# A change to a kernel

A Trainium2 kernel in raw Bass. Each change is traced through the code before it is run; then its result is given, and at the end why.

## The kernel

This version passes the check below. Parts that the changes do not touch are left out, as marked.

~~~python
import concourse.bass as bass
from concourse import mybir
from contextlib import ExitStack
P = 128
GROUP = 16
HIDDEN = 32
KERNELS = 4
CHUNKS = 7
RING = 2 * CHUNKS
BANKS = 7
X_SCALE = 256.0
W_TOP = 2.0 ** 15
GN_EPS = 1e-5
BN_EPS = 1e-5
def columns(ct):
# ... lines 16 to 18 left out
    at, where = 0, {}
    for name, n in sizes:
        where[name] = (at, at + n)
        at += n
    return where, at
class Turn:
    def __init__(self, engine, i):
        self.engine, self.i, self.known = engine, i, {}
    def at(self, per_turn, c):
        if isinstance(self.i, int):
            return self.i * per_turn + c
        if per_turn not in self.known:
            self.known[per_turn] = self.engine.snap(self.i * per_turn)
        return self.known[per_turn] + c
def build(nc, x, wt, par, out):
    f32, f16 = mybir.dt.float32, mybir.dt.float16
    ALU, ACT, AX = mybir.AluOpType, mybir.ActivationFunctionType, mybir.AxisListType
    B, C, HW = x.shape
    CT = C // P
    COLS = HW // CHUNKS
    TURNS = B // 2
    HEADS = 2 * CT + KERNELS
    where, n_par = columns(CT)
    x_d = x.rearrange("b (t p) n -> b p t n", p=P)
    out_d = out.rearrange("b (t p) n -> b p t n", p=P)
    ctx = ExitStack()
    with ctx:
        def sb(name, shape, dt=f32):
            return ctx.enter_context(nc.sbuf_tensor(name, shape, dt))
        def sem(name):
            return ctx.enter_context(nc.semaphore(name))
        xs = sb("x_ring", [P, RING, CT, COLS])
        xn = sb("x_norm", [P, 2, CT, COLS])
        xhi = sb("x_hi", [P, 2, CT, COLS], f16)
        xlo = sb("x_lo", [P, 2, CT, COLS], f16)
        y = sb("y", [P, 2, CT, COLS])
        w = sb("weight", [P, KERNELS, CT, C])
        mix = sb("mixed_weight", [P, CT, C])
        whi = sb("w_hi", [P, 2, CT, C], f16)
        wlo = sb("w_lo", [P, 2, CT, C], f16)
        pa = sb("params", [P, n_par])
        ones = sb("ones", [P, P])
        bst = sb("chunk_stats", [P, 2, CT, CHUNKS, 6])
# ... lines 62 to 74 left out
        tmp = sb("newton", [P, CT])
        rstd = sb("rstd", [P, CT])
        nscale = sb("norm_scale", [P, 2, CT])
        nbias = sb("norm_bias", [P, 2, CT])
        pooled = sb("pooled", [P, CT])
        fcp = sb("fc_pooled", [P, CT, HIDDEN])
        fcs = sb("fc_sums", [P, HIDDEN])
        hid = sb("hidden", [P, HIDDEN])
        prod = sb("head_products", [P, HEADS, HIDDEN])
        z = sb("logits", [P, HEADS])
        kmax = sb("kernel_max", [P, 1])
        ez = sb("exp_logits", [P, HEADS])
        sig = sb("sigmoids", [P, 2 * CT])
        ksum = sb("kernel_sum", [P, 1])
        katt = sb("kernel_att", [P, KERNELS])
        catt = sb("channel_att_scaled", [P, CT])
        oscale = sb("out_scale", [P, 2, CT])
        V36 = CT + HIDDEN
        v_all = sb("bn_vars", [P, V36])
        ln_all = sb("bn_ln", [P, V36])
        r_all = sb("bn_guess", [P, V36])
        t_all = sb("bn_newton", [P, V36])
        rs_all = sb("bn_rstd", [P, V36])
# ... lines 98 to 104 stand in the diff
        wscale = sb("weight_scale", [P, 1])
        unscale = sb("weight_unscale", [P, 1])
        acc = [ctx.enter_context(nc.psum_tensor(f"product_{k}", [P, 512], f32)) for k in range(BANKS)]
# ... lines 108 to 118 stand in the diff
        stats_done = sem("stats_done")
        wsum_ready = sem("wsum_ready")
        catt_ready = sem("catt_ready")
        first_w_ready = sem("first_w_ready")
        wtop_ready = sem("wtop_ready")
        const_ready = sem("const_ready")
        means_ready = sem("means_ready")
        mv_clear = sem("mv_clear")
        var_ready = sem("var_ready")
        norm_ready = sem("norm_ready")
        pooled_ready = sem("pooled_ready")
        logits_ready = sem("logits_ready")
        att_ready = sem("att_ready")
        mix_ready = sem("mix_ready")
        first_mix_ready = sem("first_mix_ready")
        wlo_ready = sem("wlo_ready")
        lo_ready = sem("lo_ready")
        add_done = sem("add_done")
        ln_ready = sem("ln_ready")
        guess_ready = sem("guess_ready")
        exp_ready = sem("exp_ready")
        mix0_ready = sem("mix0_ready")
        whi_ready = sem("whi_ready")
        abs_done = sem("abs_done")
        first_whi_ready = sem("first_whi_ready")
# ... lines 144 to 187 stand in the diff
                if t == CT - 1:
                    ins.then_inc(xn_ready, 1)
# ... lines 190 to 200 stand in the diff
            def guess(turn, b):
                act.wait_ge(var_ready, turn.at(2, b + 1))
                nc.scalar.activation(ln[:, :], ve[:, :], ACT.Ln).then_inc(ln_ready, 1)
                act.wait_ge(ln_ready, turn.at(2, b + 2))
                nc.scalar.activation(r0[:, :], ln[:, :], ACT.Exp, scale=-0.5).then_inc(guess_ready, 1)
            def exponentials(turn, b):
                act.wait_ge(logits_ready, turn.at(2, b + 1))
                nc.scalar.activation(ez[:, :], z[:, :], ACT.Exp, scale=-1.0).then_inc(exp_ready, 1)
            def first_mix(turn, b):
                act.wait_ge(att_ready, turn.at(2, b + 1))
                if b or not isinstance(turn.i, int):
                    act.wait_ge(wlo_ready, turn.at(2, b))
                nc.scalar.activation(mix[:, :, :], w[:, 0], ACT.Copy, scale=katt[:, 0:1]).then_inc(mix0_ready, 1)
            def split_weight(turn, b):
                act.wait_ge(mix_ready, turn.at(2, b))
# ... lines 216 to 271 stand in the diff
        def _(dve):
            done = [0]
            def step(ins):
                done[0] += 1
                ins.then_inc(order, 1)
            def after(turn):
                dve.wait_ge(order, turn.at(2 * STEPS, done[0]))
            STEPS = 31 + CT
            def stats(turn, f, t):
                if t == 0:
                    dve.wait_ge(chunk_in[f % RING], turn.at(16, 16 * (f // RING + 1)))
                ins = nc.vector.bn_stats(bst[:, f // CHUNKS % 2, t, f % CHUNKS], xs[:, f % RING, t])
                if t == CT - 1:
                    ins.then_inc(stats_done, 1)
            def split(turn, f):
                dve.wait_ge(hi_ready, turn.at(RING, f + 1))
                nc.vector.tensor_tensor(xlo[:, f % 2], xn[:, f % 2], xhi[:, f % 2], ALU.subtract).then_inc(lo_ready, 1)
            def add(turn, s, half):
                dve.wait_ge(evac_done, turn.at(4 * RING, BANKS + 4 * s + 2 * half + 2))
                two = slice(2 * half, 2 * half + 2)
                nc.vector.tensor_tensor(xs[:, s, two], xs[:, s, two], y[:, s % 2, two], ALU.add).then_inc(add_done, 1)
            def newton(turn, r, guess_, v, t):
                step(nc.vector.tensor_tensor(t, guess_, guess_, ALU.mult))
                after(turn)
                step(nc.vector.tensor_tensor(t, t, v, ALU.mult))
                after(turn)
                step(nc.vector.tensor_scalar(t, t, -0.5, 1.5, ALU.mult, ALU.add))
                after(turn)
                step(nc.vector.tensor_tensor(r, guess_, t, ALU.mult))
                after(turn)
            def stats_complete(turn, b):
                dve.wait_ge(stats_done, turn.at(RING, CHUNKS * (b + 1)))
            def channel_means(turn, b):
                for t in range(CT):
                    ins = nc.vector.bn_aggr(mv[:, t], bst[:, b % 2, t].rearrange("p c k -> p (c k)"))
                ins.then_inc(means_ready, 1)
            def halves(tile):
                return tile.rearrange("p (g c) -> p g c", c=GROUP)
            def group_mean(turn, b):
                dve.wait_ge(means_ready, turn.at(2, b + 1))
                step(nc.vector.transpose(turned[:, :], mv[:, :, :].rearrange("p t k -> p (t k)")))
                after(turn)
                step(nc.vector.reduce_sum(group_sum[:, 0], halves(turned[:, :]), AX.X))
                after(turn)
                step(nc.vector.tensor_scalar(back[:, 0], group_sum[:, 0].unsqueeze(2).to_broadcast([P, SQ // GROUP, GROUP]),
                                             1.0 / GROUP, None, ALU.mult))
                after(turn)
            def group_var(turn, b):
                step(nc.vector.tensor_tensor(away[:, :], turned[:, :], back[:, 0].rearrange("p g c -> p (g c)"), ALU.subtract))
                after(turn)
                step(nc.vector.tensor_tensor(spread[:, :], away[:, :], away[:, :], ALU.mult))
# ... lines 323 to 331 left out
                nc.vector.scalar_tensor_tensor(out=ve[:, :], in0=grouped[:, 0, 0:CT, 1], scalar=GN_EPS,
                                               in1=grouped[:, 1, 0:CT, 0], op0=ALU.add,
                                               op1=ALU.add).then_inc(var_ready, 1)
                step(nc.vector.tensor_tensor(dev[:, :], mv[:, 0:CT, 0], grouped[:, 0, 0:CT, 0], ALU.subtract))
                step(nc.vector.tensor_copy(gm[:, :], grouped[:, 0, 0:CT, 0]))
            def norms(turn, b):
                u = b % 2
                dve.wait_ge(guess_ready, turn.at(2, b + 2))
# ... lines 340 to 343 left out
                nc.vector.scalar_tensor_tensor(out=nbias[:, u], in0=gm[:, :], scalar=-1.0, in1=nscale[:, u],
                                               op0=ALU.mult, op1=ALU.mult).then_inc(norm_ready, 1)
# ... lines 346 to 348 left out
                nc.vector.tensor_reduce(fcs[:, :], fcp[:, :, :].rearrange("p t a -> p a t"), AX.X,
                                        ALU.add).then_inc(pooled_ready, 1)
            def logits(turn, b):
                dve.wait_ge(hid_done, turn.at(2, b + 1))
# ... lines 353 to 355 left out
                after(turn)
                step(nc.vector.tensor_tensor(hid[:, :], hid[:, :], p_("abn_b"), ALU.add))
                after(turn)
                step(nc.vector.scalar_tensor_tensor(out=prod[:, :, :],
                                                    in0=hid[:, :].unsqueeze(1).to_broadcast([P, HEADS, HIDDEN]),
                                                    scalar=0.0, in1=p_("heads").rearrange("p (j a) -> p j a", a=HIDDEN),
                                                    op0=ALU.max, op1=ALU.mult))
                after(turn)
                step(nc.vector.tensor_reduce(z[:, :], prod[:, :, :], AX.X, ALU.add))
                after(turn)
                step(nc.vector.tensor_tensor(z[:, :], z[:, :], p_("head_bias"), ALU.add))
                after(turn)
                step(nc.vector.reduce_max(kmax[:, :], z[:, 2 * CT:HEADS], AX.X))
                after(turn)
                nc.vector.tensor_scalar(z[:, 2 * CT:HEADS], z[:, 2 * CT:HEADS], kmax[:, 0:1], -1.0,
                                        ALU.subtract, ALU.mult).then_inc(logits_ready, 1)
            def attentions(turn, b):
                dve.wait_ge(exp_ready, turn.at(2, b + 1))
                step(nc.vector.tensor_scalar(sig[:, :], ez[:, 0:2 * CT], 1.0, None, ALU.add))
                step(nc.vector.reduce_sum(ksum[:, :], ez[:, 2 * CT:HEADS], AX.X))
                after(turn)
                step(nc.vector.reciprocal(sig[:, :], sig[:, :]))
                step(nc.vector.reciprocal(ksum[:, :], ksum[:, :]))
                after(turn)
                nc.vector.tensor_scalar(katt[:, :], ez[:, 2 * CT:HEADS], ksum[:, 0:1], None,
                                        ALU.mult).then_inc(att_ready, 1)
            def scaled_attentions(turn, b):
                after(turn)
                step(nc.vector.tensor_tensor(oscale[:, b % 2], sig[:, CT:2 * CT], inv[:, :], ALU.mult))
                return nc.vector.tensor_scalar(catt[:, :], sig[:, 0:CT], wscale[:, 0:1], None, ALU.mult)
            def mix_kernel(turn, b, k):
                if k == 1:
                    dve.wait_ge(att_ready, turn.at(2, b + 1))
                    dve.wait_ge(mix0_ready, turn.at(2, b + 1))
                else:
                    after(turn)
                ins = nc.vector.scalar_tensor_tensor(out=mix[:, :, :], in0=w[:, k], scalar=katt[:, k:k + 1],
                                                     in1=mix[:, :, :], op0=ALU.mult, op1=ALU.add)
                if k == KERNELS - 1:
                    ins.then_inc(mix_ready, 1)
                else:
                    step(ins)
            def split_weight(turn, b, t):
                if t == 0:
                    dve.wait_ge(mix_ready, turn.at(2, b))
                dve.wait_ge(whi_ready, turn.at(2 * CT, CT * b + t + 1))
                ins = nc.vector.scalar_tensor_tensor(out=wlo[:, b % 2, t], in0=mix[:, t], scalar=catt[:, t:t + 1],
                                                     in1=whi[:, b % 2, t], op0=ALU.mult, op1=ALU.subtract)
                if t == CT - 1:
                    ins.then_inc(wlo_ready, 1)
# ... lines 406 to 425 stand in the diff
            stats_complete(start, 0)
# ... lines 427 to 483 stand in the diff
            step(nc.vector.reciprocal(wscale[:, :], wall[:, :]))
            step(nc.vector.tensor_scalar(unscale[:, :], wall[:, :], 1.0 / (W_TOP * X_SCALE), None, ALU.mult))
            after(start)
# ... lines 487 to 499 stand in the diff
                near, far = CHUNKS * (u + 1), CHUNKS * (u + 2)
# ... lines 501 to 549 stand in the diff
                pe.wait_ge(pooled_ready, turn.at(2, b + 1))
                nc.tensor.matmul(hid_p, ones[:, :], fcs[:, :], start=True, stop=True).then_inc(hid_done, 1)
            start = Turn(pe, 0)
            pe.wait_ge(params_in, 16)
            pe.wait_ge(const_ready, 1)
            hidden(start, 0)
            pe.wait_ge(wsum_ready, 1)
            nc.tensor.matmul(top_row, wsum1[:, 0:1], p_("ident"), start=True, stop=True).then_inc(top_moved, 1)
            pe.wait_ge(wtop_ready, 1)
            nc.tensor.matmul(top_all, ones[0:1, :], wtop[0:1, 0:1], start=True, stop=True).then_inc(top_moved, 1)
            def product(turn, s, o):
                k = 4 * s + o
                u = s // CHUNKS
                if o == 0:
# ... lines 564 to 571 stand in the diff
                for t in range(CT):
                    hi, lo = xhi[:, s % 2, t], xlo[:, s % 2, t]
                    nc.tensor.matmul(bank, whi[:, u, t, cols], hi, start=(t == 0), stop=False)
# ... lines 575 to 590 stand in the diff
           L0_conv_fl_w, L0_conv_fl_b, L0_conv_kn_w, L0_conv_kn_b, L0_conv_weight, L0_conv_bn_g, L0_conv_bn_b,
           L0_conv_bn_m, L0_conv_bn_v):
    import numpy as np
    import concourse.bacc as bacc
    from concourse.bass_utils import run_bass_kernel_spmd
    x = np.asarray(x)
    B, C, H, W = x.shape
    CT = C // P
    where, n_par = columns(CT)
    f = np.float32
    par = np.zeros((P, n_par), f)
    def put(name, a):
        a = np.asarray(a)
        lo, hi = where[name]
        par[:, lo:hi] = a.reshape(-1, hi - lo)
    def by_channel(a):
        a = np.asarray(a)
        return np.swapaxes(a.reshape(CT, P, *a.shape[1:]), 0, 1)
# ... lines 609 to 620 left out
    wt = np.ascontiguousarray(np.asarray(L0_conv_weight).reshape(KERNELS, C, CT, P).transpose(3, 0, 2, 1))
    nc = bacc.Bacc("TRN2", target_bir_lowering=False, num_devices=1)
    arrays = {"x": np.ascontiguousarray(x.reshape(B, C, H * W)), "wt": wt, "par": par}
    args = [nc.dram_tensor(n, a.shape, mybir.dt.from_np(a.dtype), kind="ExternalInput").ap() for n, a in arrays.items()]
    out = nc.dram_tensor("out", (B, C, H * W), mybir.dt.float32, kind="ExternalOutput").ap()
    build(nc, *args, out)
    r = run_bass_kernel_spmd(nc, [arrays], core_ids=[0])
    return r.results[0]["out"].reshape(B, C, H, W)
~~~

## The check

Each version is built for the chip and then run in the instruction-level simulator with its race detector on. The run must end, and the outputs must be finite and agree with the reference within bounds. A version can fail by a data race, a semaphore race, a deadlock, NaN or inf, wrong values, a read of memory that it has not written, or a refusal by the build. The simulator fills memory that was never written with NaN and refuses most reads of bytes that still belong to an earlier tile.

## Change 1, to the kernel above

~~~diff
--- before.py
+++ after.py
@@ -98,7 +98,7 @@
         inv = sb("bn_scale", [P, CT])
         arow = sb("abn_scale", [P, HIDDEN])
         obias = sb("out_bias", [P, CT])
-        wsum = sb("weight_abs_sums", [P, KERNELS])
+        wsum = sb("weight_abs_sums", [P, 2 * KERNELS])
         wsum1 = sb("weight_abs_sum", [P, 1])
         wtop = sb("weight_top", [1, 1])
         wall = sb("weight_top_all", [P, 1])
@@ -108,11 +108,15 @@
         small = ctx.enter_context(nc.psum_tensor("small", [P, 512], f32))
         hid_p = small[:, 256:256 + HIDDEN]
         top_row, top_all = small[0:1, 64:64 + P], small[:, 200:201]
-        y_free = y[:, :, :, :].rearrange("p a t n -> p (a t n)")[:, 0:CT * C]
+        HALF_W = CT // 2 * C
+        y_free = y[:, :, :, :].rearrange("p a t n -> p (a t n)")
+        xhi0 = whi[:, 1].rearrange("p t c -> p (t c)")[:, 0:CT * COLS].rearrange("p (t n) -> p t n", t=CT)
+        xlo0 = wlo[:, 1].rearrange("p t c -> p (t c)")[:, 0:CT * COLS].rearrange("p (t n) -> p t n", t=CT)
+        xn0 = y[:, 1]
         def p_(name):
             return pa[:, where[name][0]:where[name][1]]
         params_in = sem("params_in")
-        weight_in = [sem(f"weight_in_{k}") for k in range(KERNELS)]
+        weight_in = [sem(f"weight_in_{j}") for j in range(2 * KERNELS)]
         chunk_in = [sem(f"chunk_in_{k}") for k in range(RING)]
         chunk_out = [sem(f"chunk_out_{k}") for k in range(RING)]
         order = sem("vector_order")
@@ -144,44 +148,68 @@
         xn_ready = sem("xn_ready")
         hi_ready = sem("hi_ready")
         evac_done = sem("evac_done")
+        bn_order = sem("bn_order")
+        bn_vars_ready = sem("bn_vars_ready")
+        bn_guess_ready = sem("bn_guess_ready")
+        bn_ready = sem("bn_ready")
+        xn0_ready = sem("xn0_ready")
+        first_hi_ready = sem("first_hi_ready")
+        first_mix0_ready = sem("first_mix0_ready")
+        half_in = [sem(f"half_in_{h}") for h in range(2)]
+        tail_biased = sem("tail_biased")
+        tail_done = [sem(f"tail_done_{t}") for t in range(CT)]
+        tail_out = [sem(f"tail_out_{t}") for t in range(CT)]
         mm_done = sem("mm_done")
         top_moved = sem("top_moved")
         hid_done = sem("hid_done")
         block = ctx.enter_context(nc.Block())
         NORM_AHEAD, SPLIT_AHEAD = 2, 1
+        EARLY_ADDS = 6
         @block.sync
         def _(sp):
             def load(b, slot):
                 n = slot % CHUNKS
                 sp.dma_start(xs[:, slot], x_d[b, :, :, n * COLS:(n + 1) * COLS]).then_inc(chunk_in[slot], 16)
-            sp.dma_start(pa[:, :], par).then_inc(params_in, 16)
             for slot in range(RING):
-                if slot == CHUNKS + 2:
-                    for k in range(KERNELS):
-                        sp.dma_start(w[:, k], wt[:, k]).then_inc(weight_in[k], 16)
+                if slot == CHUNKS:
+                    sp.dma_start(pa[:, :], par).then_inc(params_in, 16)
+                    for j in range(2 * KERNELS):
+                        k, half = divmod(j, 2)
+                        two = slice(half * CT // 2, (half + 1) * CT // 2)
+                        sp.dma_start(w[:, k, two], wt[:, k, two]).then_inc(weight_in[j], 16)
                 load(slot // CHUNKS, slot)
-            def body(i, last):
+            def body(i, last, first=False):
                 turn = Turn(sp, i)
-                for s in range(RING):
+                for s in range(RING - 1 if last else RING):
                     n = s % CHUNKS
                     b = 2 * i + s // CHUNKS
-                    sp.wait_ge(add_done, turn.at(2 * RING, 4 + 2 * (s + 1)))
+                    if first and s < EARLY_ADDS:
+                        for h in range(2):
+                            sp.wait_ge(half_in[h], 16 * (s + 1))
+                    else:
+                        sp.wait_ge(add_done, turn.at(2 * RING, 4 + 2 * (s + 1)))
                     sp.dma_start(out_d[b, :, :, n * COLS:(n + 1) * COLS], xs[:, s]).then_inc(chunk_out[s], 16)
                     if not last:
                         sp.wait_ge(chunk_out[s], turn.at(16, 16))
                         load(b + 2, s)
-            with sp.Fori(0, TURNS - 1) as i:
+            body(0, False, True)
+            with sp.Fori(1, TURNS - 1) as i:
                 body(i, False)
             body(TURNS - 1, True)
+            for t in range(CT):
+                sp.wait_ge(tail_done[t], 1)
+                sp.dma_start(out_d[B - 1, :, t, (CHUNKS - 1) * COLS:], xs[:, RING - 1, t]).then_inc(tail_out[t], 16)
             for s in range(RING):
-                sp.wait_ge(chunk_out[s], 16 * TURNS)
+                sp.wait_ge(chunk_out[s], 16 * (TURNS if s < RING - 1 else TURNS - 1))
+            for t in range(CT):
+                sp.wait_ge(tail_out[t], 16)
         @block.scalar
         def _(act):
-            def norm(turn, f, t):
+            def norm(turn, f, t, fresh=False):
                 u = f // CHUNKS % 2
                 if t == 0:
                     act.wait_ge(norm_ready, turn.at(2, f // CHUNKS + 1))
-                    if f >= 2 or not isinstance(turn.i, int):
+                    if not fresh:
                         act.wait_ge(lo_ready, turn.at(RING, f - 1))
                 ins = nc.scalar.activation(xn[:, f % 2, t], xs[:, f % RING, t], ACT.Identity,
                                            bias=nbias[:, u, t:t + 1], scale=nscale[:, u, t:t + 1])
@@ -190,11 +218,14 @@
             def split(turn, f):
                 act.wait_ge(xn_ready, turn.at(RING, f + 1))
                 nc.scalar.activation(xhi[:, f % 2], xn[:, f % 2], ACT.Copy).then_inc(hi_ready, 1)
-            def evacuate(turn, s, t):
+            def evacuate(turn, s, t, first):
                 k = 4 * s + t
                 u = s // CHUNKS
                 act.wait_ge(mm_done, turn.at(4 * RING, k + 1))
-                if t % 2 == 0:
+                if first and s < 2 + EARLY_ADDS:
+                    if s >= 2 and t % 2 == 0:
+                        act.wait_ge(half_in[t // 2], 16 * (s - 1))
+                elif t % 2 == 0:
                     act.wait_ge(add_done, turn.at(2 * RING, 2 * s + t // 2 + 1))
                 nc.scalar.activation(y[:, s % 2, t], acc[k % BANKS][:, 0:COLS], ACT.Identity,
                                      bias=obias[:, t:t + 1], scale=oscale[:, u, t:t + 1]).then_inc(evac_done, 1)
@@ -216,56 +247,104 @@
                 for t in range(CT):
                     nc.scalar.activation(whi[:, b % 2, t], mix[:, t], ACT.Copy,
                                          scale=catt[:, t:t + 1]).then_inc(whi_ready, 1)
+            def top(j):
+                k, half = divmod(j, 2)
+                two = slice(half * CT // 2, (half + 1) * CT // 2)
+                act.wait_ge(weight_in[j], 16)
+                if j > 2:
+                    act.wait_ge(abs_done, j - 2)
+                room = y_free[:, j % 3 * HALF_W:(j % 3 + 1) * HALF_W].rearrange("p (t n) -> p t n", n=C)
+                nc.scalar.activation(room, w[:, k, two], ACT.Abs, accum_out=wsum[:, j:j + 1]).then_inc(abs_done, 1)
+            def first_hi(s, t):
+                if s == 0 and t == 0:
+                    act.wait_ge(norm_ready, 1)
+                nc.scalar.activation(xhi0[:, t] if s == 0 else xhi[:, 1, t], xs[:, s, t], ACT.Identity,
+                                     bias=nbias[:, 0, t:t + 1], scale=nscale[:, 0, t:t + 1]).then_inc(first_hi_ready, 1)
+            def mix_first(o):
+                cols = slice(o * P, (o + 1) * P)
+                if o == 1:
+                    act.wait_ge(att_ready, 1)
+                nc.scalar.activation(mix[:, :, cols], w[:, 0, :, cols], ACT.Copy,
+                                     scale=katt[:, 0:1]).then_inc(first_mix0_ready, 1)
+            def weight_hi(o):
+                cols = slice(o * P, (o + 1) * P)
+                if o == 0:
+                    act.wait_ge(catt_ready, 1)
+                act.wait_ge(first_mix_ready, o + 1)
+                for t in range(CT):
+                    nc.scalar.activation(whi[:, 0, t, cols], mix[:, t, cols], ACT.Copy,
+                                         scale=catt[:, t:t + 1]).then_inc(first_whi_ready, 1)
             act.preload_act_table_set("natural_log_exp_and_others")
             act.sem_inc(evac_done, BANKS)
+            act.sem_inc(ln_ready, 1)
+            act.sem_inc(guess_ready, 1)
+            act.sem_inc(whi_ready, CT)
+            act.sem_inc(mix0_ready, 1)
+            act.sem_inc(xn_ready, 1)
+            act.sem_inc(hi_ready, 2)
             start = Turn(act, 0)
-            act.wait_ge(const_ready, 2)
-            nc.scalar.activation(ln_all[:, :], v_all[:, :], ACT.Ln).then_inc(ln_ready, 1)
-            act.wait_ge(ln_ready, 1)
-            nc.scalar.activation(r_all[:, :], ln_all[:, :], ACT.Exp, scale=-0.5).then_inc(guess_ready, 1)
+            act.wait_ge(bn_vars_ready, 1)
+            nc.scalar.activation(ln_all[:, :], v_all[:, :], ACT.Ln).then_inc(bn_guess_ready, 1)
+            act.wait_ge(bn_guess_ready, 1)
+            nc.scalar.activation(r_all[:, :], ln_all[:, :], ACT.Exp, scale=-0.5).then_inc(bn_guess_ready, 1)
+            top(0)
+            top(1)
             guess(start, 0)
+            for j in range(2, 6):
+                top(j)
+            first_hi(0, 0)
+            exponentials(start, 0)
+            top(6)
+            top(7)
+            for t in range(1, CT):
+                first_hi(0, t)
+            mix_first(1)
+            weight_hi(0)
+            mix_first(2)
+            first_hi(1, 0)
+            first_hi(1, 1)
+            weight_hi(1)
+            first_hi(1, 2)
+            first_hi(1, 3)
+            mix_first(3)
+            weight_hi(2)
+            norm(start, 1, 0, True)
+            norm(start, 1, 1, True)
+            weight_hi(3)
+            norm(start, 1, 2, True)
+            norm(start, 1, 3, True)
             for t in range(CT):
-                norm(start, 0, t)
-            split(start, 0)
-            for k in range(KERNELS):
-                act.wait_ge(weight_in[k], 16)
-                if k:
-                    act.wait_ge(abs_done, k)
-                nc.scalar.activation(y_free, w[:, k], ACT.Abs, accum_out=wsum[:, k:k + 1]).then_inc(abs_done, 1)
-                if k == 0:
-                    exponentials(start, 0)
-                if k == 1:
-                    first_mix(start, 0)
-            for t in range(CT):
-                norm(start, 1, t)
-            act.wait_ge(catt_ready, 1)
-            for o in range(CT):
-                cols = slice(o * P, (o + 1) * P)
-                act.wait_ge(first_mix_ready, o + 1)
-                for t in range(CT):
-                    ins = nc.scalar.activation(whi[:, 0, t, cols], mix[:, t, cols], ACT.Copy, scale=catt[:, t:t + 1])
-                    ins.then_inc(whi_ready if o == 0 else first_whi_ready, 1)
-            def body(i, last):
+                norm(start, 2, t, True)
+            split(start, 2)
+            def body(i, last, first=False):
                 turn = Turn(act, i)
+                early = {"guess": (3, 3), "exp": (4, 2), "mix": (4, 2), "split": (5, 3)}
+                usual = {"guess": (3, 0), "exp": (4, 0), "mix": (4, 1), "split": (5, 2)}
                 for s in range(RING):
                     n, b = s % CHUNKS, s // CHUNKS + 1
                     prepare = not (last and b == 2)
+                    at = early if first and b == 1 else usual
                     for t in range(CT):
-                        if t == 0 and not (last and s + SPLIT_AHEAD >= RING):
+                        if t == 0 and not (first and s < 2) and not (last and s + SPLIT_AHEAD >= RING):
                             split(turn, s + SPLIT_AHEAD)
-                        evacuate(turn, s, t)
-                        if not (last and s + NORM_AHEAD >= RING):
+                        if not (last and s == RING - 1):
+                            evacuate(turn, s, t, first)
+                        if last and s == RING - 2:
+                            nc.scalar.activation(xs[:, s + 1, t], xs[:, s + 1, t], ACT.Identity,
+                                                 bias=obias[:, t:t + 1]).then_inc(tail_biased, 1)
+                        if not (first and s == 0) and not (last and s + NORM_AHEAD >= RING):
                             norm(turn, s + NORM_AHEAD, t)
                         if prepare:
-                            if (n, t) == (3, 0):
+                            if (n, t) == at["guess"]:
                                 guess(turn, b)
-                            if (n, t) == (4, 0):
+                            if (n, t) == at["exp"]:
                                 exponentials(turn, b)
-                            if (n, t) == (4, 1):
+                            if (n, t) == at["mix"]:
                                 first_mix(turn, b)
-                            if (n, t) == (5, 2):
+                            if (n, t) == at["split"]:
                                 split_weight(turn, b)
-            with act.Fori(0, TURNS - 1) as i:
+            body(0, False, True)
+            with act.Fori(1, TURNS - 1) as i:
                 body(i, False)
             body(TURNS - 1, True)
         @block.vector
@@ -406,20 +485,9 @@
                 else:
                     step(ins)
             start = Turn(dve, 0)
-            dve.sem_inc(add_done, 4)
+            dve.sem_inc(add_done, 4 + 2 * EARLY_ADDS)
             nc.vector.memset(mv[:, :, :], 0.0).then_inc(mv_clear, 1)
             nc.vector.memset(ones[:, :], 1.0).then_inc(const_ready, 1)
-            dve.wait_ge(params_in, 16)
-            nc.vector.tensor_scalar(v_all[:, :], pa[:, where["bn_v"][0]:where["abn_v"][1]], BN_EPS, None,
-                                    ALU.add).then_inc(const_ready, 1)
-            dve.wait_ge(guess_ready, 1)
-            newton(start, rs_all[:, :], r_all[:, :], v_all[:, :], t_all[:, :])
-            step(nc.vector.tensor_tensor(inv[:, :], p_("bn_g"), rs_all[:, 0:CT], ALU.mult))
-            step(nc.vector.tensor_tensor(arow[:, :], p_("abn_g"), rs_all[:, CT:V36], ALU.mult))
-            after(start)
-            step(nc.vector.tensor_tensor(obias[:, :], p_("bn_m"), inv[:, :], ALU.mult))
-            after(start)
-            step(nc.vector.tensor_tensor(obias[:, :], p_("bn_b"), obias[:, :], ALU.subtract))
             for f in range(CHUNKS):
                 for t in range(CT):
                     stats(start, f, t)
@@ -427,57 +495,49 @@
             dve.wait_ge(mv_clear, 1)
             channel_means(start, 0)
             group_mean(start, 0)
-            for t in range(CT):
-                stats(start, CHUNKS, t)
             group_var(start, 0)
-            stats(start, CHUNKS + 1, 0)
             norms(start, 0)
-            stats(start, CHUNKS + 1, 1)
-            stats(start, CHUNKS + 1, 2)
+            dve.wait_ge(bn_ready, 1)
             logits(start, 0)
-            stats(start, CHUNKS + 1, 3)
             attentions(start, 0)
-            split(start, 0)
-            def first_mix(o):
+            def add_kernel(o, k):
                 cols = slice(o * P, (o + 1) * P)
+                if k == 1 and o:
+                    dve.wait_ge(first_mix0_ready, o)
+                else:
+                    after(start)
                 if o == 0:
-                    dve.wait_ge(att_ready, 1)
-                    dve.wait_ge(mix0_ready, 1)
-                for k in range(1, KERNELS):
-                    if k > 1:
-                        after(start)
-                    if o == 0:
-                        dve.wait_ge(weight_in[k], 16)
-                    ins = nc.vector.scalar_tensor_tensor(out=mix[:, :, cols], in0=w[:, k, :, cols],
-                                                         scalar=katt[:, k:k + 1], in1=mix[:, :, cols],
-                                                         op0=ALU.mult, op1=ALU.add)
-                    if k == KERNELS - 1:
-                        ins.then_inc(first_mix_ready, 1)
-                    else:
-                        step(ins)
+                    for half in range(2):
+                        dve.wait_ge(weight_in[2 * k + half], 16)
+                ins = nc.vector.scalar_tensor_tensor(out=mix[:, :, cols], in0=w[:, k, :, cols],
+                                                     scalar=katt[:, k:k + 1], in1=mix[:, :, cols],
+                                                     op0=ALU.mult, op1=ALU.add)
+                if k == KERNELS - 1:
+                    ins.then_inc(first_mix_ready, 1)
+                else:
+                    step(ins)
             def first_split(o):
                 cols = slice(o * P, (o + 1) * P)
                 dve.wait_ge(first_mix_ready, o + 1)
                 for t in range(CT):
-                    if o == 0:
-                        dve.wait_ge(whi_ready, t + 1)
-                    else:
-                        dve.wait_ge(first_whi_ready, CT * (o - 1) + t + 1)
-                    ins = nc.vector.scalar_tensor_tensor(out=wlo[:, 0, t, cols], in0=mix[:, t, cols],
-                                                         scalar=catt[:, t:t + 1], in1=whi[:, 0, t, cols],
-                                                         op0=ALU.mult, op1=ALU.subtract)
-                    if t == CT - 1:
-                        ins.then_inc(first_w_ready, 1)
-                    elif (o, t) == (0, 0):
-                        ins.then_inc(wlo_ready, 1)
-                    else:
-                        step(ins)
-            first_mix(0)
-            first_mix(1)
-            dve.wait_ge(abs_done, KERNELS)
+                    dve.wait_ge(first_whi_ready, CT * o + t + 1)
+                    nc.vector.scalar_tensor_tensor(out=wlo[:, 0, t, cols], in0=mix[:, t, cols],
+                                                   scalar=catt[:, t:t + 1], in1=whi[:, 0, t, cols],
+                                                   op0=ALU.mult, op1=ALU.subtract).then_inc(first_w_ready, 1)
+            def first_norm(t):
+                nc.vector.tensor_scalar(xn0[:, t], xs[:, 0, t], nscale[:, 0, t:t + 1], nbias[:, 0, t:t + 1],
+                                        ALU.mult, ALU.add).then_inc(xn0_ready, 1)
+            dve.wait_ge(att_ready, 1)
+            for half in range(2):
+                dve.wait_ge(weight_in[half], 16)
+            step(nc.vector.tensor_scalar(mix[:, :, 0:P], w[:, 0, :, 0:P], katt[:, 0:1], None, ALU.mult))
+            add_kernel(0, 1)
+            dve.wait_ge(abs_done, 2 * KERNELS)
             nc.vector.reduce_sum(wsum1[:, :], wsum[:, :], AX.X).then_inc(wsum_ready, 1)
+            add_kernel(0, 2)
             dve.wait_ge(top_moved, 1)
             nc.vector.reduce_max(wtop[:, :], top_row, AX.X).then_inc(wtop_ready, 1)
+            add_kernel(0, 3)
             dve.wait_ge(top_moved, 2)
             step(nc.vector.tensor_scalar(wall[:, :], top_all, 1e-30, None, ALU.max))
             after(start)
@@ -487,13 +547,32 @@
             step(nc.vector.tensor_scalar(wscale[:, :], wscale[:, :], W_TOP, None, ALU.mult))
             step(nc.vector.tensor_scalar(inv[:, :], inv[:, :], unscale[:, 0:1], None, ALU.mult))
             scaled_attentions(start, 0).then_inc(catt_ready, 1)
+            add_kernel(1, 1)
             dve.wait_ge(catt_ready, 1)
-            for o in range(CT):
-                if o > 1:
-                    first_mix(o)
-                first_split(o)
-            for t in range(CT):
-                stats(start, CHUNKS + 2, t)
+            first_split(0)
+            add_kernel(1, 2)
+            add_kernel(1, 3)
+            add_kernel(2, 1)
+            first_split(1)
+            add_kernel(2, 2)
+            add_kernel(2, 3)
+            add_kernel(3, 1)
+            first_split(2)
+            add_kernel(3, 2)
+            add_kernel(3, 3)
+            first_norm(0)
+            first_norm(1)
+            first_split(3)
+            first_norm(2)
+            first_norm(3)
+            dve.wait_ge(xn0_ready, CT)
+            dve.wait_ge(first_hi_ready, CT)
+            nc.vector.tensor_tensor(xlo0, xn0, xhi0, ALU.subtract).then_inc(lo_ready, 1)
+            dve.wait_ge(first_hi_ready, 2 * CT)
+            dve.wait_ge(xn_ready, 2)
+            nc.vector.tensor_tensor(xlo[:, 1], xn[:, 1], xhi[:, 1], ALU.subtract).then_inc(lo_ready, 1)
+            dve.sem_inc(wlo_ready, 1)
+            split(start, 2)
             before = done[0]
             def stats_at(s, t):
                 u, n = divmod(s, CHUNKS)
@@ -501,49 +580,105 @@
                 whole = {(0, 0): near + 3, (0, 2): near + 4, (1, 0): near + 5, (1, 3): near + 6,
                          (2, 2): far, (4, 0): far + 1, (6, 2): far + 2}
                 return [(whole[n, t], tile) for tile in range(CT)] if (n, t) in whole else []
-            def body(i, last):
+            def first_stats_at(s, t):
+                whole = {(0, 0): 7, (0, 1): 8, (0, 2): 9, (0, 3): 10, (2, 2): 11, (2, 3): 12, (3, 0): 13,
+                         (6, 1): 14, (6, 2): 15, (6, 3): 16}
+                return [(whole[s, t], tile) for tile in range(CT)] if (s, t) in whole else []
+            def body(i, last, first=False):
                 turn = Turn(dve, i)
                 done[0] = before
+                early = {"means": (3, 1), "mean": (3, 1), "var": (3, 1), "norms": (4, 0), "logits": (4, 2),
+                         "att": (4, 3), "mix": [(5, 0), (5, 1), (5, 2)], "split": {(6, 0): (0, 1, 2, 3)}}
+                usual = {"means": (2, 0), "mean": (2, 1), "var": (3, 0), "norms": (3, 1), "logits": (3, 3),
+                         "att": (4, 1), "mix": [(4, 2), (5, 0), (5, 1)], "split": {(5, 3): (0, 1), (6, 0): (2, 3)}}
                 for s in range(RING):
                     n, b = s % CHUNKS, s // CHUNKS + 1
                     prepare = not (last and b == 2)
+                    at = early if first and b == 1 else usual
                     for t in range(CT):
-                        if t == 0 and s:
-                            if prepare and n == 2:
-                                stats_complete(turn, b)
+                        if (n, t) == (2, 0) and prepare and at is usual:
+                            stats_complete(turn, b)
+                        if t == 0 and s and not (first and s - 1 < EARLY_ADDS):
                             add(turn, s - 1, 1)
-                        for f, tile in stats_at(s, t):
+                        for f, tile in (first_stats_at if first and s < CHUNKS else stats_at)(s, t):
                             if not (last and f >= RING):
                                 stats(turn, f, tile)
-                        if prepare and (n, t) == (3, 1):
+                        if prepare and (n, t) == at["norms"]:
                             norms(turn, b)
-                        if prepare and (n, t) == (4, 1):
+                        if prepare and (n, t) == at["att"]:
                             attentions(turn, b)
                             step(scaled_attentions(turn, b))
-                        if t == 1 and not (last and s + SPLIT_AHEAD >= RING):
+                        if t == 1 and not (first and s < 2) and not (last and s + SPLIT_AHEAD >= RING):
                             split(turn, s + SPLIT_AHEAD)
-                        if t == 2:
+                        if t == 2 and not (first and s < EARLY_ADDS) and not (last and s == RING - 1):
                             add(turn, s, 0)
                         if prepare:
-                            if (n, t) == (2, 0):
+                            if (n, t) == at["means"]:
+                                if at is early:
+                                    stats_complete(turn, b)
                                 channel_means(turn, b)
-                            if (n, t) == (2, 1):
+                            if (n, t) == at["mean"]:
                                 group_mean(turn, b)
-                            if (n, t) == (3, 0):
+                            if (n, t) == at["var"]:
                                 group_var(turn, b)
-                            if (n, t) == (3, 3):
+                            if (n, t) == at["logits"]:
                                 logits(turn, b)
-                            if (n, t) in ((4, 2), (5, 0), (5, 1)):
-                                mix_kernel(turn, b, {(4, 2): 1, (5, 0): 2, (5, 1): 3}[n, t])
-                            if (n, t) in ((5, 3), (6, 0)):
-                                for j in {3: (0, 1), 0: (2, 3)}[t]:
+                            if (n, t) in at["mix"]:
+                                mix_kernel(turn, b, 1 + at["mix"].index((n, t)))
+                            if (n, t) in at["split"]:
+                                for j in at["split"][n, t]:
                                     split_weight(turn, b, j)
                     if s == CHUNKS - 1:
                         assert done[0] - before == STEPS, done[0] - before
-                add(turn, RING - 1, 1)
-            with dve.Fori(0, TURNS - 1) as i:
+                if not last:
+                    add(turn, RING - 1, 1)
+                    return
+                for t in range(CT):
+                    k = CT * (RING - 1) + t
+                    dve.wait_ge(tail_biased, t + 1)
+                    dve.wait_ge(mm_done, turn.at(4 * RING, k + 1))
+                    nc.vector.scalar_tensor_tensor(out=xs[:, RING - 1, t], in0=acc[k % BANKS][:, 0:COLS],
+                                                   scalar=oscale[:, 1, t:t + 1], in1=xs[:, RING - 1, t],
+                                                   op0=ALU.mult, op1=ALU.add).then_inc(tail_done[t], 1)
+            body(0, False, True)
+            with dve.Fori(1, TURNS - 1) as i:
                 body(i, False)
             body(TURNS - 1, True)
+        @block.gpsimd
+        def _(pool):
+            done = [0]
+            def step(ins):
+                done[0] += 1
+                ins.then_inc(bn_order, 1)
+            def after():
+                pool.wait_ge(bn_order, done[0])
+            pool.wait_ge(params_in, 16)
+            nc.gpsimd.tensor_scalar(v_all[:, :], pa[:, where["bn_v"][0]:where["abn_v"][1]], BN_EPS, None,
+                                    ALU.add).then_inc(bn_vars_ready, 1)
+            pool.wait_ge(bn_guess_ready, 2)
+            step(nc.gpsimd.tensor_tensor(t_all[:, :], r_all[:, :], r_all[:, :], ALU.mult))
+            after()
+            step(nc.gpsimd.tensor_tensor(t_all[:, :], t_all[:, :], v_all[:, :], ALU.mult))
+            after()
+            step(nc.gpsimd.tensor_scalar(t_all[:, :], t_all[:, :], -0.5, 1.5, ALU.mult, ALU.add))
+            after()
+            step(nc.gpsimd.tensor_tensor(rs_all[:, :], r_all[:, :], t_all[:, :], ALU.mult))
+            after()
+            step(nc.gpsimd.tensor_tensor(inv[:, :], p_("bn_g"), rs_all[:, 0:CT], ALU.mult))
+            step(nc.gpsimd.tensor_tensor(arow[:, :], p_("abn_g"), rs_all[:, CT:V36], ALU.mult))
+            after()
+            step(nc.gpsimd.tensor_tensor(obias[:, :], p_("bn_m"), inv[:, :], ALU.mult))
+            after()
+            nc.gpsimd.tensor_tensor(obias[:, :], p_("bn_b"), obias[:, :], ALU.subtract).then_inc(bn_ready, 1)
+            def add(s, half):
+                pool.wait_ge(evac_done, BANKS + 4 * s + 2 * half + 2)
+                if s:
+                    pool.wait_ge(half_in[half], 16 * s)
+                two = slice(2 * half, 2 * half + 2)
+                pool.dma_start(xs[:, s, two], y[:, s % 2, two], accum_op=ALU.add).then_inc(half_in[half], 16)
+            for s in range(EARLY_ADDS):
+                for half in range(2):
+                    add(s, half)
         @block.tensor
         def _(pe):
             def hidden(turn, b):
@@ -564,8 +699,6 @@
                     if s % CHUNKS == 0:
                         pe.wait_ge(wlo_ready, turn.at(2, u + 1))
                     pe.wait_ge(lo_ready, turn.at(RING, s + 1))
-                if s == 0:
-                    pe.wait_ge(first_w_ready, o + 1)
                 pe.wait_ge(evac_done, turn.at(4 * RING, k + 1))
                 bank = acc[k % BANKS][:, 0:COLS]
                 cols = slice(o * P, (o + 1) * P)
@@ -575,16 +708,43 @@
                     nc.tensor.matmul(bank, whi[:, u, t, cols], lo, start=False, stop=False)
                     ins = nc.tensor.matmul(bank, wlo[:, u, t, cols], hi, start=False, stop=(t == CT - 1))
                 ins.then_inc(mm_done, 1)
-            def body(i, last):
+            def first_part(s, o, low):
+                k = CT * s + o
+                hi, lo = (xhi0, xlo0) if s == 0 else (xhi[:, 1], xlo[:, 1])
+                bank = acc[k % BANKS][:, 0:COLS]
+                cols = slice(o * P, (o + 1) * P)
+                if low:
+                    pe.wait_ge(lo_ready, s + 1)
+                    for t in range(CT):
+                        ins = nc.tensor.matmul(bank, whi[:, 0, t, cols], lo[:, t], start=False, stop=(t == CT - 1))
+                    ins.then_inc(mm_done, 1)
+                    return
+                pe.wait_ge(evac_done, k + 1)
+                for t in range(CT):
+                    pe.wait_ge(first_hi_ready, CT * s + t + 1)
+                    pe.wait_ge(first_w_ready, CT * o + t + 1)
+                    nc.tensor.matmul(bank, whi[:, 0, t, cols], hi[:, t], start=(t == 0), stop=False)
+                    nc.tensor.matmul(bank, wlo[:, 0, t, cols], hi[:, t], start=False, stop=False)
+            def first_products():
+                for s, o in ((0, 0), (0, 1), (1, 0), (1, 1), (0, 2), (1, 2), (0, 3)):
+                    first_part(s, o, False)
+                for s, o in ((0, 0), (0, 1), (0, 2), (0, 3), (1, 0), (1, 1), (1, 2)):
+                    first_part(s, o, True)
+                first_part(1, 3, False)
+                first_part(1, 3, True)
+            def body(i, last, first=False):
                 turn = Turn(pe, i)
-                for s in range(RING):
+                if first:
+                    first_products()
+                for s in range(2 if first else 0, RING):
                     n, b = s % CHUNKS, s // CHUNKS + 1
                     prepare = not (last and b == 2)
                     for o in range(CT):
                         product(turn, s, o)
-                        if prepare and (n, o) == (3, 2):
+                        if prepare and (n, o) == ((4, 1) if first and b == 1 else (3, 2)):
                             hidden(turn, b)
-            with pe.Fori(0, TURNS - 1) as i:
+            body(0, False, True)
+            with pe.Fori(1, TURNS - 1) as i:
                 body(i, False)
             body(TURNS - 1, True)
 def kernel(x, L0_conv_fc_w, L0_conv_abn_g, L0_conv_abn_b, L0_conv_abn_m, L0_conv_abn_v, L0_conv_ch_w, L0_conv_ch_b,
~~~

### Trace

1. Hunks in order.
 - `wsum` widens to 2*KERNELS. `y_free` becomes all of `y`, and `xhi0`, `xlo0`, `xn0` alias `whi[:,1]`, `wlo[:,1]`, `y[:,1]`. `weight_in` gets 8 entries.
 - New semaphores are added. SP moves the `par` load, splits the weight loads, peels turn 0 and adds a tail store.
 - ACT: `norm`, `evacuate` and the start change, there are pre-increments, and the body has early places.
 - DVE: the start is rewritten, six early adds are skipped, and the tail reads PSUM.
 - Pool: BN work and accumulating DMAs. PE: `first_products`, then the loop from 1.

2. Aliases. `p_`, HIDDEN and CT = 4 go with C = 512; COLS is HW/7, not printed. The old `y_free` of 2048 elements needs COLS ≥ 256, and one PSUM bank caps it at 512. The three rooms need 3072 of 8*COLS, so COLS ≥ 384; `xhi0` needs 4*COLS ≤ 2048. A 56x56 image gives COLS 448: 3584 and 1792, and both fit. The shape itself is not printed. SBUF grows by 16 bytes only.

3. Who still uses `y` when `xn0` is written? `top(j)` reuses room j%3 and waits `abs_done >= j-2`; j=3 waits 1 and j=7 waits 5, each the count after room j-3. DVE waits `abs_done` 8 before `wsum1`, well before `first_norm`. Later `evacuate(1,t)` overwrites `y[:,1]` after `mm_done` 5, which needs the low parts, which need `lo_ready` 1, incremented by the instruction that reads `xn0`. Closed.

4. Is `pa` read on DVE without its removed `params_in` wait? In `norms(start,0)` the wait is `guess_ready >= 2`. The pre-increment gives 1, and the other comes from `guess`'s Exp, which ACT issues after `bn_vars_ready` 1, itself from Pool after `params_in`. The chain orders the params load. `logits` comes after `bn_ready` too, whose last Pool instruction follows `after()` covering `inv`, `arow` and the product. Each dependent Pool step has its wait. Lines 323-331 are left out and might read `pa` earlier; the printed lines show nothing of the kind.

5. Pre-increments against targets.
 - `ln_ready`: 1 then 2, wait 2. `guess_ready`: start 2, next guess 3, wait b+2 = 3.
 - `xn_ready`: 1, norm 1 gives 2, norm 2 gives 3. `hi_ready`: 2, split 2 gives 3.
 - `whi_ready`: 4, b=1 waits 5..8. `mix0_ready`: 1, b=1 waits 2.
 - `wlo_ready`: 1, s=7 waits 2. All agree.

6. Start weights. Column block 0 of kernel 0 is written by DVE, and blocks 1..3 by ACT `mix_first`. DVE `add_kernel(o,1)` waits `first_mix0_ready` o; block 0 uses `after`. ACT order is mix 1, whi 0, mix 2, whi 1, mix 3, whi 2, whi 3. DVE order is add(0,*), catt, add(1,1), split 0, add(1,2), add(1,3), add(2,1), split 1, add(2,2), add(2,3), add(3,1), split 2, add(3,2), add(3,3), split 3. whi(2) needs `first_mix_ready` 3 from add(2,3), which precedes the split 2 that waits for it. whi(3) likewise follows add(3,3). No cycle.

7. PE first part. High parts take k = 0,1,4,5,2,6,3, which are seven distinct banks. Low parts finish 0,1,2,3,4,5,6 and then k=7 in bank 0 with `evac_done` 8 (7 + evac 0). `mm_done` thus rises in k order, matching ACT's k+1 waits. Does interleaving open groups clear bits? `start=True` affects its own bank only, as the Trainium skill's PSUM page says of `first_mm`, and no two open groups share a bank. Does k=7 deadlock? Evac 0 needs only `mm_done` 1, already given.

8. Chunk buffers. DVE `xlo[:,1]` waits first_hi 8 and xn 2. In turn 0, ACT at s=1 runs `norm(3)`, waiting `lo_ready` 2, so the reader of `xn[:,1]` is done. At s=2 `split(3)` overwrites `xhi[:,1]` after evac(1,3), hence `mm_done` 8. `xlo[:,1]` is rewritten on DVE after `hi_ready` 4, which follows the same. `norm(4)` waits `lo_ready` 3. The aliases in `whi[:,1]` and `wlo[:,1]` are rewritten at (5,3) and (6,0), after many `mm_done` waits.

9. Pool adds. s=0 half 0 waits `evac_done` 9, which is after evac(0,1). Each later DMA waits `half_in[half]` 16*s, so each semaphore has one DMA in flight, which avoids the shared-count hazard the Trainium skill's DMA page describes. ACT evac s=2 waits 16*1, s=7 waits 16*6, then s=8 waits `add_done` 17: pre-increment 16 plus DVE add(6,0). SP s=5 waits 96 on both halves; s=6 waits `add_done` 18. The turn ends at 32, as turn 1 expects. An fp32 accumulate from the Pool queue is legal. The readers stats, norm, `first_norm` and `first_hi` of `xs[:,s]` all precede evac s.

10. Early schedule, turn 0. Stats 7..13 end at (3,0). Means, mean and var run at (3,1); ACT guess at (3,3); norms (4,0); PE hidden after product(4,1); logits (4,2); exp (4,2); att (4,3); mix (5,0..2). PE s=3 needs split(3) from DVE (2,1), and s=4 needs split(4), issued at (3,1) before `channel_means`. ACT norm(7) is at s=5, after norms. No wait points forward in a ring. Stats 14..16 need SP reloads of slots 0..2, dependent on Pool adds 0..2 alone. Coverage 7..16, then 17..20 from `near`, loses none. The step count is unchanged, since each routine still runs once by s=6, so the assertion on STEPS holds.

11. `dve.sem_inc(wlo_ready,1)` is a sequencer increment, not a completion. Could ACT's `first_mix(b=1)` overwrite `mix` too soon? It also waits `att_ready` 2, produced by a much later DVE instruction, and `xn0_ready` 4 was waited before the increment. VectorE is strict FIFO in the Trainium skill's PSUM page. Closed.

12. Tail. ACT adds `obias` in place to `xs[:,13,t]` at s=12; norm(13) ran at s=11. DVE waits `tail_biased` and `mm_done` k+1, then reads banks 3,4,5,6. Bank 6 (k=55) was evacuated as k=48 before PE rewrote it, so no ACT read meets it. add(12,1) waits 7+52 = 59, exactly what ACT gives. One PSUM input and one SBUF input is legal. `chunk_out[13]` waits TURNS-1.

13. Small bank: `hid_p` is read before `wsum_ready`, and `top_row` before `wtop_ready`. The next hidden waits `pooled_ready` 2, after the `top_all` read.

14. Nothing found fails. The riskiest access is `xn0` over the abs rooms and `y[:,1]`, closed by `abs_done` 8 and `lo_ready` 1. What remains is left-out lines and detector strictness; the forecast is a pass.

Verdict before the run: it passes the check (chance of passing: 83 in 100).

### Result

The version passed the check. It also gave the right result on a Trainium2 chip.

## Why change 1 passed

A near version deadlocked:

~~~text
DeadlockException: Deadlock detected!
simulate(): machine quiescent with 8 timeline(s) still parked — deadlock:
  Core 0: DVE waits for an instruction of its own.
  The program has branches, so an instruction said to be still to come may never run.
  Core 0: DVE is stuck at I-1745 (EventSemaphore, just before kernel.py:362): stats_done (Sem138) is 13 and must be >= 14. DVE I-1749 (BNStats, kernel.py:362) would add 1, but comes 4 instructions after this wait, on the same engine; 28 more instructions would add to it.
[cut]
~~~

From that version to this one:

~~~diff
--- before.py
+++ after.py
@@ -597,5 +597,5 @@
                     at = early if first and b == 1 else usual
                     for t in range(CT):
-                        if t == 0 and prepare and n == at["means"][0]:
+                        if (n, t) == (2, 0) and prepare and at is usual:
                             stats_complete(turn, b)
                         if t == 0 and s and not (first and s - 1 < EARLY_ADDS):
@@ -615,4 +615,6 @@
                         if prepare:
                             if (n, t) == at["means"]:
+                                if at is early:
+                                    stats_complete(turn, b)
                                 channel_means(turn, b)
                             if (n, t) == at["mean"]:
~~~

The riskiest place is the first-turn wait for chunk statistics on the Vector queue. `stats_complete(turn, 1)` waits for `stats_done` at 7 * 2 = 14. The start code adds 7 (chunks 0 to 6). `first_stats_at` adds chunks 7 to 12 by (2,3), making 13, and chunk 13 only at (3,0), from the same queue.

The near version tested `t == 0 and prepare and n == at["means"][0]`. With early `"means": (3, 1)` this fires at (3,0), before the stats call in that slot. The message matches: `stats_done` is 13, must be >= 14, and the BNStats that would add 1 comes 4 instructions later on DVE. The other queues then park, likely behind it.

Here the top-of-slot wait needs `at is usual`, and the early one stands directly before `channel_means` at (3,1), after chunk 13. In the usual schedule the chunk that completes the batch is issued in an earlier slot (chunk 13 of a middle turn at (1,3)), so waiting at (2,0) is safe.

The deciding rule, an in-order engine cannot pass a wait whose increment it issues later, comes from the message and from the Trainium skill's PSUM page, which calls the Vector queue strict FIFO. The chip run passed; the near version's behaviour on a chip is not run.

The trace in hindsight. The forecast was right. 

Step 10 decided it: "Stats 7..13 end at (3,0)" and means at (3,1) is the order that holds. It never names the `stats_done` wait of 14 nor where `stats_complete` sits, so "No wait points forward in a ring" was asserted for the one wait that broke nearby. It also stops its coverage at 20; `far` to `far + 2` add 21 to 23 in turn 0.

Step 2 assumed a 56x56 image, and step 4 rested partly on left-out lines 323-331; the pass leaves no fault there for the tested shape. Step 11 rested on FIFO order plus `att_ready`; the result settles it for these runs.

To carry over. When a change moves producers and a wait on one in-order queue into a new schedule, count the semaphore at the wait's exact slot, including whether it precedes or follows the producer issued in that same slot.
